# Separate staging buffer and split queues for the first front loads, and a re-ordered hand-over from the attention phase to the MLP phase

A Trainium2 kernel in raw Bass, reviewed for correctness before it was run.

## The reference

~~~python
import numpy as np
import jax
import jax.numpy as jnp
def _softmax(x, axis=-1):
    return jax.nn.softmax(x, axis=axis)
def _gelu(x):
    return jax.nn.gelu(x, approximate=True)
def _silu(x):
    return jax.nn.silu(x)
def _sigmoid(x):
    return jax.nn.sigmoid(x)
def _layernorm(x, axis=-1, eps=1e-05):
    m = jnp.mean(x, axis=axis, keepdims=True)
    v = jnp.var(x, axis=axis, keepdims=True)
    return (x - m) / jnp.sqrt(v + eps)
def _scatter_add(tgt, idx, src, axis=0):
    return tgt.at[idx].add(src)
def _segment_sum(src, seg, n):
    return jax.ops.segment_sum(src, seg, n)
kernel_name = 'mk_conv_seq_d1_conv_nhwc96_r2_b53883'
def setup_inputs(seed: int=0):
    np.random.seed(seed)
    _w = jnp.asarray
    def _rec_inputs():
        import jax
        import jax.numpy as jnp
        _gk = jax.random.key(seed)
        x = -0.0002221 + 1 * jax.random.normal(jax.random.fold_in(_gk, 1), (4, 128, 128, 48), jnp.float32)
        return x
    x = _rec_inputs()
    def _L0_conv_setup():
        import jax, jax.numpy as jnp
        import numpy as np
        B, H, W, C = (4, 128, 128, 48)
        WIN = 8
        HEADS = 3
        HD = C // HEADS
        SCALE = HD ** (-0.5)
        N = WIN * WIN
        HID = 4 * C
        def _rel_pos_index(w):
            coords = np.stack(np.meshgrid(np.arange(w), np.arange(w), indexing='ij')).reshape(2, -1)
            rel = coords[:, :, None] - coords[:, None, :]
            rel = rel.transpose(1, 2, 0).astype(np.int64)
            rel[:, :, 0] += w - 1
            rel[:, :, 1] += w - 1
            rel[:, :, 0] *= 2 * w - 1
            return jnp.asarray(rel.sum(-1))
        REL_IDX = _rel_pos_index(WIN)
        def layernorm(x, g, b, eps=1e-05):
            mu = jnp.mean(x, -1, keepdims=True)
            var = jnp.mean(jnp.square(x - mu), -1, keepdims=True)
            return (x - mu) * jax.lax.rsqrt(var + eps) * g + b
        key = jax.random.key(seed)
        ks = jax.random.split(key, 8)
        s = 0.02
        return {'x': jax.random.normal(ks[0], (B, H, W, C), jnp.float32), 'norm1_g': jnp.ones((C,), jnp.float32), 'norm1_b': jnp.zeros((C,), jnp.float32), 'qkv_w': jax.random.normal(ks[1], (C, 3 * C), jnp.float32) * s, 'qkv_b': jnp.zeros((3 * C,), jnp.float32), 'proj_w': jax.random.normal(ks[2], (C, C), jnp.float32) * s, 'proj_b': jnp.zeros((C,), jnp.float32), 'rel_bias_table': jax.random.normal(ks[3], ((2 * WIN - 1) ** 2, HEADS), jnp.float32) * s, 'norm2_g': jnp.ones((C,), jnp.float32), 'norm2_b': jnp.zeros((C,), jnp.float32), 'fc1_w': jax.random.normal(ks[4], (C, HID), jnp.float32) * s, 'fc1_b': jnp.zeros((HID,), jnp.float32), 'fc2_w': jax.random.normal(ks[5], (HID, C), jnp.float32) * s, 'fc2_b': jnp.zeros((C,), jnp.float32)}
    _L0_conv_all = _L0_conv_setup()
    _L0_conv_in = {k: v for k, v in _L0_conv_all.items() if k in ('norm1_g', 'norm1_b', 'qkv_w', 'qkv_b', 'proj_w', 'proj_b', 'rel_bias_table', 'norm2_g', 'norm2_b', 'fc1_w', 'fc1_b', 'fc2_w', 'fc2_b')}
    del _L0_conv_all
    return {'x': x, 'L0_conv_norm1_g': _L0_conv_in['norm1_g'], 'L0_conv_norm1_b': _L0_conv_in['norm1_b'], 'L0_conv_qkv_w': _L0_conv_in['qkv_w'], 'L0_conv_qkv_b': _L0_conv_in['qkv_b'], 'L0_conv_proj_w': _L0_conv_in['proj_w'], 'L0_conv_proj_b': _L0_conv_in['proj_b'], 'L0_conv_rel_bias_table': _L0_conv_in['rel_bias_table'], 'L0_conv_norm2_g': _L0_conv_in['norm2_g'], 'L0_conv_norm2_b': _L0_conv_in['norm2_b'], 'L0_conv_fc1_w': _L0_conv_in['fc1_w'], 'L0_conv_fc1_b': _L0_conv_in['fc1_b'], 'L0_conv_fc2_w': _L0_conv_in['fc2_w'], 'L0_conv_fc2_b': _L0_conv_in['fc2_b']}
def reference(x, L0_conv_norm1_g, L0_conv_norm1_b, L0_conv_qkv_w, L0_conv_qkv_b, L0_conv_proj_w, L0_conv_proj_b, L0_conv_rel_bias_table, L0_conv_norm2_g, L0_conv_norm2_b, L0_conv_fc1_w, L0_conv_fc1_b, L0_conv_fc2_w, L0_conv_fc2_b):
    import jax
    import jax.numpy as jnp
    def _L0_conv_ref(x, norm1_g, norm1_b, qkv_w, qkv_b, proj_w, proj_b, rel_bias_table, norm2_g, norm2_b, fc1_w, fc1_b, fc2_w, fc2_b):
        import jax, jax.numpy as jnp
        import numpy as np
        B, H, W, C = (4, 128, 128, 48)
        WIN = 8
        HEADS = 3
        HD = C // HEADS
        SCALE = HD ** (-0.5)
        N = WIN * WIN
        HID = 4 * C
        def _rel_pos_index(w):
            coords = np.stack(np.meshgrid(np.arange(w), np.arange(w), indexing='ij')).reshape(2, -1)
            rel = coords[:, :, None] - coords[:, None, :]
            rel = rel.transpose(1, 2, 0).astype(np.int64)
            rel[:, :, 0] += w - 1
            rel[:, :, 1] += w - 1
            rel[:, :, 0] *= 2 * w - 1
            return jnp.asarray(rel.sum(-1))
        REL_IDX = _rel_pos_index(WIN)
        def layernorm(x, g, b, eps=1e-05):
            mu = jnp.mean(x, -1, keepdims=True)
            var = jnp.mean(jnp.square(x - mu), -1, keepdims=True)
            return (x - mu) * jax.lax.rsqrt(var + eps) * g + b
        shortcut = x
        h = layernorm(x, norm1_g, norm1_b)
        hw = h.reshape(B, H // WIN, WIN, W // WIN, WIN, C)
        hw = hw.transpose(0, 1, 3, 2, 4, 5).reshape(-1, N, C)
        Bw = hw.shape[0]
        qkv = hw @ qkv_w + qkv_b
        qkv = qkv.reshape(Bw, N, 3, HEADS, HD)
        q = jnp.transpose(qkv[:, :, 0], (0, 2, 1, 3))
        k = jnp.transpose(qkv[:, :, 1], (0, 2, 1, 3))
        v = jnp.transpose(qkv[:, :, 2], (0, 2, 1, 3))
        attn = jnp.einsum('bhnd,bhmd->bhnm', q * SCALE, k)
        bias = rel_bias_table[REL_IDX].transpose(2, 0, 1)
        attn = jax.nn.softmax(attn + bias[None], axis=-1)
        out = jnp.einsum('bhnm,bhmd->bhnd', attn, v)
        out = out.transpose(0, 2, 1, 3).reshape(Bw, N, C)
        out = out @ proj_w + proj_b
        out = out.reshape(B, H // WIN, W // WIN, WIN, WIN, C)
        out = out.transpose(0, 1, 3, 2, 4, 5).reshape(B, H, W, C)
        x = shortcut + out
        h2 = layernorm(x, norm2_g, norm2_b)
        mlp = jax.nn.gelu(h2 @ fc1_w + fc1_b, approximate=False) @ fc2_w + fc2_b
        return x + mlp
    def _gn(v, G=32, eps=1e-05):
        B_, H_, W_, C_ = v.shape
        g = v.reshape(B_, H_, W_, G, C_ // G)
        m = jnp.mean(g, axis=(1, 2, 4), keepdims=True)
        s = jnp.var(g, axis=(1, 2, 4), keepdims=True)
        return ((g - m) / jnp.sqrt(s + eps)).reshape(v.shape)
    def _ln_c(v, eps=1e-06):
        m = jnp.mean(v, axis=-1, keepdims=True)
        s = jnp.var(v, axis=-1, keepdims=True)
        return (v - m) / jnp.sqrt(s + eps)
    def _ln_t(v, eps=1e-05):
        m = jnp.mean(v, axis=-1, keepdims=True)
        s = jnp.var(v, axis=-1, keepdims=True)
        return (v - m) / jnp.sqrt(s + eps)
    def _to_tokens(v):
        B_, H_, W_, C_ = v.shape
        return v.reshape(B_, H_ * W_, C_)
    def _from_tokens(t, like):
        return t.reshape(like.shape)
    x = _L0_conv_ref(x, L0_conv_norm1_g, L0_conv_norm1_b, L0_conv_qkv_w, L0_conv_qkv_b, L0_conv_proj_w, L0_conv_proj_b, L0_conv_rel_bias_table, L0_conv_norm2_g, L0_conv_norm2_b, L0_conv_fc1_w, L0_conv_fc1_b, L0_conv_fc2_w, L0_conv_fc2_b)
    return x
_drawn_inputs = setup_inputs
def setup_inputs(seed=0):
    import zlib
    import numpy as np
    out = dict(_drawn_inputs(seed))
    spreads = {'L0_conv_norm1_g': (1.0, 0.6),
     'L0_conv_norm1_b': (0.0, 0.8),
     'L0_conv_qkv_b': (0.0, 0.715),
     'L0_conv_proj_b': (0.0, 0.1),
     'L0_conv_norm2_g': (1.0, 0.6),
     'L0_conv_norm2_b': (0.0, 0.8),
     'L0_conv_fc1_b': (0.0, 0.447),
     'L0_conv_fc2_b': (0.0, 0.1)}
    factors = {'L0_conv_qkv_w': 8.0,
     'L0_conv_proj_w': 5.56,
     'L0_conv_rel_bias_table': 8.0,
     'L0_conv_fc1_w': 2.78}
    for name, (base, spread) in spreads.items():
        noise = np.random.default_rng([zlib.crc32(name.encode()), seed]).standard_normal(out[name].shape)
        drawn = base * np.exp(spread * noise) if base else spread * noise
        out[name] = jnp.asarray(drawn.astype(out[name].dtype))
    for name, factor in factors.items():
        out[name] = (out[name] * factor).astype(out[name].dtype)
    return out
~~~

## The kernel before

This version passed the check below.

Parts that the change does not touch are left out, as marked.

~~~python
from contextlib import ExitStack
import numpy as np
import concourse.bass as bass
from concourse import mybir
from concourse.alu_op_type import AluOpType as ALU
F32 = mybir.dt.float32
F32R = mybir.dt.float32r
ACT = mybir.ActivationFunctionType
AX = mybir.AxisListType
IMAGES, H, W, C = 4, 128, 128, 48
WIN = 8
TOK = WIN * WIN
HEADS = 3
HD = C // HEADS
HID = 4 * C
SCALE = HD ** -0.5
EPS = 1e-5
STRIPES = IMAGES * H // WIN
BATCHES = STRIPES // 2
QUADS = 8
HALF = 4
C2 = 2 * C
ROW = 2 * WIN * C
REL = 2 * WIN - 1
TABLE = REL * REL
CHUNKS = 2 * HID // 128
MIX = 2 * 2 * HD + 2
UNITS = 4
GROUPS = 2 * WIN
PAD = 64
def swin_block(nc, x, n1g, n1b, qkvw, qkvb, projw, projb, table, n2g, n2b, w1, b1, w2, b2, out):
    with ExitStack() as ctx:
        def sb(name, shape, dtype=F32):
            return ctx.enter_context(nc.sbuf_tensor(name, shape, dtype))
        def ps(name):
            return ctx.enter_context(nc.psum_tensor(name, [128, 512], F32))
        def sem(name):
            return ctx.enter_context(nc.semaphore(name))
        x_front = x.rearrange("m (s i) (a q bj) c -> (m s) q a i (bj c)", i=WIN, a=2, bj=2 * WIN)
        x_back = x.rearrange("m (s i) (a qb j) c -> (m s) a qb i (j c)", i=WIN, a=2, j=WIN)
        out_back = out.rearrange("m (s i) (a qb j) c -> (m s) a qb i (j c)", i=WIN, a=2, j=WIN)
        x2 = sb("x2", [128, BATCHES * ROW])
        x_in = sb("x_in", [128, ROW])
        stats = sb("stats", [128, GROUPS, 6])
        small = sb("small", [128, 8, GROUPS])
        rstd = sb("rstd", [128, GROUPS])
        minus_half = sb("minus_half", [128, GROUPS])
        fourth = sb("fourth", [128, GROUPS])
        centred = sb("centred", [128, GROUPS, C])
        normed = sb("normed", [128, WIN, C2])
        tokens_t = sb("tokens_t", [C2 + 1, QUADS, 2 * TOK])
        q_blocks = sb("q_blocks", [C2, 2, UNITS, 2, 2, TOK])
        k_blocks = sb("k_blocks", [C2, 2, UNITS, 2, HEADS, TOK])
# ... lines 54 to 82 left out
        window_gains = sb("window_gains", [C2, 2])
        pos_in = sb("pos_in", [TOK, HEADS, REL * (WIN - 1) + WIN])
        pos_all = sb("pos_all", [TOK, HEADS, WIN, WIN])
        pos = sb("pos", [128, HEADS * TOK])
        ident = sb("ident", [128, 128])
        flip = sb("flip", [TOK, 2, TOK])
        row_mask = sb("row_mask", [C2, HEADS, 2])
        q_mask = sb("q_mask", [C2, 2])
        scores_ps = [ps("scores_ps0"), ps("scores_ps1")]
        probs_t_ps = ps("probs_t_ps")
        mixed_ps = ps("mixed_ps")
        x_ps = [ps(f"x_ps{i}") for i in range(4)]
        turn2_ps = x_ps[1]
        fc1_ps = [x_ps[2], x_ps[0], probs_t_ps]
        fc2_ps = scores_ps
        zeroed = sem("zeroed")
        qkv_in = sem("qkv_in")
        table_in = sem("table_in")
        weights_in = sem("weights_in")
        qkv_ok = sem("qkv_ok")
        pos_ok = sem("pos_ok")
        pos_mm = sem("pos_mm")
        pos_ready = sem("pos_ready")
        weights_ok = sem("weights_ok")
        consts_made = sem("consts_made")
        pool_step = sem("pool_step")
        setup_dve = sem("setup_dve")
        blocks_zeroed = sem("blocks_zeroed")
        bias_mm = sem("bias_mm")
        x_loaded = sem("x_loaded")
        res_loaded = sem("res_loaded")
        stats_ok = sem("stats_ok")
        normed_ok = sem("normed_ok")
        small_step = sem("small_step")
        turned = sem("turned")
        tokens_ok = sem("tokens_ok")
        q_mm = sem("q_mm")
        k_mm = sem("k_mm")
        v_mm = sem("v_mm")
        q_ok = sem("q_ok")
        k_ok = sem("k_ok")
        v_ok = sem("v_ok")
        scores_mm = sem("scores_mm")
        biased_ok = sem("biased_ok")
        max_ok = sem("max_ok")
        lowered_ok = sem("lowered_ok")
# ... lines 129 to 151 left out
        QKV_DMAS, TABLE_DMAS, WEIGHT_DMAS = 6, WIN, 21
        SMALL_STEPS = 10
        FRONT_STEPS = 14
# ... lines 155 to 157 left out
        def batches(eng, body):
# ... lines 159 to 161 left out
            body(BATCHES - 1, False, True)
        def front_batches(eng, body):
            body(0, True, False, True)
            with eng.Fori(1, BATCHES - 2) as n:
# ... lines 166 to 176 left out
        def token_view(tokens, half):
            view = tokens.rearrange("c k (ai j) -> c j (k ai)", j=WIN)
            return view[:, HALF * half:HALF * half + HALF, :]
        block = ctx.enter_context(nc.Block())
        @block.sync
        def _(sp):
            def load_front(n):
                for k in range(QUADS):
                    sp.dma_start(x_in[2 * WIN * k:2 * WIN * k + 2 * WIN, :],
                                 x_front[2 * n + k // HALF, k % HALF]).then_inc(x_loaded, 16)
            load_front(0)
            sp.wait_ge(zeroed, 1)
            counts = {qkv_in: 0, table_in: 0, weights_in: 0}
            def load(dst, src, done):
                sp.dma_start(dst, src).then_inc(done, 16)
                counts[done] += 1
            def row(v):
                return v.rearrange("(o n) -> o n", o=1)
            def column(v):
                return v.rearrange("(n o) -> n o", o=1)
            def load_twice(dst, src, done):
                for b in range(2):
                    load(dst[C * b:C * b + C, :], src, done)
            load_twice(wqkv_in[:, :], qkvw, qkv_in)
            load_twice(gains[:, 0:1], column(n1g), qkv_in)
            load(shifts[0:C, C2:C2 + 1], column(n1b), qkv_in)
            load(bias_row[C2:C2 + 1, 0:3 * C], row(qkvb), qkv_in)
            for pi in range(WIN):
                load(pos_in[WIN * pi:WIN * pi + WIN, :, :], bass.AP(
                    table.tensor, REL * pi, [[1, WIN], [TABLE, HEADS], [1, REL * (WIN - 1) + WIN]]), table_in)
            for a in range(2):
                at = PAD * a
                load(wfc1_in[at:at + C, :], w1, weights_in)
                load(wfc1_in[at + C:at + C + 1, :], row(b1), weights_in)
                load(fc1_gain[at:at + C, :], column(n2g), weights_in)
                load(fc1_shift[:, at + C:at + C + 1], column(n2b), weights_in)
            for h in range(HEADS):
                for a in range(2):
                    at = HD * (2 * h + a)
                    load(wproj[at:at + HD, C * a:C * a + C], projw[HD * h:HD * h + HD, :], weights_in)
            for b in range(2):
                load(wproj[C2:C2 + 1, C * b:C * b + C], row(projb), weights_in)
                at = HID * b
                while at < HID * (b + 1):
                    end = min(HID * (b + 1), (at // 128 + 1) * 128)
                    load(wfc2[at % 128:at % 128 + end - at, at // 128, C * b:C * b + C],
                         w2[at - HID * b:end - HID * b, :], weights_in)
                    at = end
            load(fc2_bias[:, :], row(b2).to_broadcast([128, C]), weights_in)
            assert tuple(counts.values()) == (QKV_DMAS, TABLE_DMAS, WEIGHT_DMAS), counts
            sp.wait_ge(small_step, 10)
            load_front(1)
            def body(n, more):
                if more:
                    sp.wait_ge(small_step, FRONT_STEPS * (n + 1) + 10)
                    load_front(n + 2)
                wait(sp, x2_ok, 2 * n)
                for s in range(2):
                    for a in range(2):
                        sp.dma_start(x2[64 * s:64 * s + 64, bass.ds(n * ROW + a * (ROW // 2), ROW // 2)],
                                     x_back[2 * n + s, a]).then_inc(res_loaded, 16)
            body(0, True)
            with sp.Fori(1, BATCHES - 2) as n:
                body(n, True)
            body(BATCHES - 2, False)
            body(BATCHES - 1, False)
            with sp.Fori(0, BATCHES) as n:
                sp.wait_ge(out_ok, 2 * n + 2)
                for s in range(2):
                    for a in range(2):
                        sp.dma_start(out_back[2 * n + s, a],
                                     x2[64 * s:64 * s + 64, bass.ds(n * ROW + a * (ROW // 2), ROW // 2)]
                                     ).then_inc(stored, 16)
            sp.wait_ge(stored, 64 * BATCHES)
        def norm_sums(pool, done, step):
            mean_even, mean_odd, sq_even, sq_odd = (stats[:, :, f] for f in (1, 4, 2, 5))
            total, gap, squares, gap2, mean, scaled, quarter, variance = (small[:, f, :] for f in range(8))
            pool.tensor_tensor(total, mean_even, mean_odd, ALU.add).then_inc(step, 1)
            pool.tensor_tensor(gap, mean_even, mean_odd, ALU.subtract).then_inc(step, 1)
            pool.tensor_tensor(squares, sq_even, sq_odd, ALU.add).then_inc(step, 1)
            pool.wait_ge(step, done + 3)
            pool.tensor_tensor(gap2, gap, gap, ALU.mult).then_inc(step, 1)
            pool.tensor_scalar(mean, total, 0.5, None, ALU.mult).then_inc(step, 1)
            pool.tensor_scalar(scaled, squares, 1.0 / C, EPS, ALU.mult, ALU.add).then_inc(step, 1)
            pool.wait_ge(step, done + 6)
            pool.tensor_tensor(quarter, gap2, fourth[:, :], ALU.mult).then_inc(step, 1)
            pool.wait_ge(step, done + 7)
            pool.tensor_tensor(variance, scaled, quarter, ALU.add).then_inc(step, 1)
        def centre(pool, source, groups, step):
            pool.tensor_tensor(centred[:, groups, :], source[:, groups, :], broadcast(small[:, 4, groups], 2, C),
                               ALU.subtract).then_inc(step, 1)
# ... lines 268 to 276 left out
        def _(pool):
# ... lines 278 to 299 left out
            pool.affine_select(out=window_mask[:, :], in_=window_mask[:, :], compare_op=ALU.is_ge, fill=0.0,
                               base=C - 1, pattern=[[C, 2]], channel_multiplier=-1)
            pool.affine_select(out=row_mask[:, :, :], in_=row_mask[:, :, :], compare_op=ALU.is_ge, fill=0.0,
                               base=HD - 1, pattern=[[2 * HD, HEADS], [HD, 2]], channel_multiplier=-1
                               ).then_inc(consts_made, 1)
            x_groups = x_in[:, :].rearrange("p (g c) -> p g c", c=C)
            def front_sums(n):
                pool.wait_ge(stats_ok, n + 1)
                norm_sums(pool, FRONT_STEPS * n, small_step)
            def front_centre(n):
                for w in range(2):
                    centre(pool, x_groups, slice(WIN * w, WIN * w + WIN), small_step)
                pool.wait_ge(small_step, FRONT_STEPS * n + 8)
            def front_root(half, w):
                at = WIN * w + HALF * half
                root(pool, slice(at, at + HALF), small_step)
            def front_scale(n, half):
                pool.wait_ge(small_step, FRONT_STEPS * n + 12 + 2 * half)
                wait(pool, turned, 2 * n - 1 + half)
                scale_half(pool, half, normed[:, :, :].rearrange("p j (w c) -> p w j c", w=2)).then_inc(normed_ok, 1)
            def back_groups(n):
# ... lines 321 to 330 left out
            def back_scale(n, half):
                wait(pool, turned2, 2 * n - 1 + half)
                target = normed2[:, :, :, 0:C].rearrange("p j w c -> p w j c")
                scale_half(pool, half, target).then_inc(normed2_ok, 1)
            def lower(g, k):
                wait(pool, max_ok, g + 1)
                wait(pool, probs_ok, g - 1)
                pool.tensor_tensor(lowered[:, k % 2, :, :], biased[:, k % 2, :, :],
                                   broadcast(row_top[:, k % 2, :], 2, TOK), ALU.subtract).then_inc(lowered_ok, 1)
            front_sums(0)
            front_centre(0)
            for half in range(2):
                front_root(half, 0)
                front_root(half, 1)
                front_scale(0, half)
            def body(n, first, last, more):
                for k in range(QUADS):
                    lower(QUADS * n + k, k)
                    if first and k == 1:
                        front_sums(1)
                        front_centre(1)
                    if k == (2 if first else 0) and not last:
                        front_root(0, 0)
                        front_root(0, 1)
                    if k == (2 if first else 1) and not last:
                        front_root(1, 0)
                        front_root(1, 1)
                    if k == (3 if first else 2) and not last:
                        front_scale(n + 1, 0)
                        front_scale(n + 1, 1)
                    if k == 6 and more:
                        front_sums(n + 2)
                    if k == 7 and more:
                        front_centre(n + 2)
                    if last and k == 2:
                        back_sums(0)
                        back_centre(0)
                    if last and k == 3:
                        back_root(0)
                    if last and k in (4, 5):
                        back_scale(0, k - 4)
            front_batches(pool, body)
# ... lines 373 to 381 left out
        def _(pe):
# ... lines 383 to 388 left out
            def project_q(bank, part):
                pe.matmul(bank[0:C2, :], wqkv[:, 0:C2], group_tokens(part), start=True, stop=True).then_inc(q_mm, 1)
            def project_k(bank, part):
                pe.matmul(bank[0:C2, :], wqkv[:, C2:2 * C2], group_tokens(part), start=True, stop=True).then_inc(k_mm, 1)
            def project_v(bank, part):
                for u in range(UNITS):
# ... lines 395 to 410 left out
            def mix(k):
# ... lines 412 to 416 left out
                mm.then_inc(mixed_mm, 1)
            def turn_heads(bank, part):
                for u in range(UNITS):
                    mm = pe.transpose(bank[0:C2, 128 * u:128 * u + 128], heads[:, part, u, :], ident[:, :])
                mm.then_inc(heads_turned, 1)
            def project_heads(bank, half):
                for m in range(HALF):
                    mm = pe.matmul(bank[:, C2 * m:C2 * m + C2], heads_t[:, HALF * half + m, :], wproj[:, :],
                                   start=True, stop=True)
                mm.then_inc(proj_mm, 1)
            def turn_tokens2(half):
                for m in range(HALF):
                    mm = pe.transpose(turn2_ps[:, 128 * m:128 * m + 128],
                                      normed2[:, HALF * half + m, :, :].rearrange("p w c -> p (w c)"), ident[:, :])
                mm.then_inc(turned2, 1)
            def fc1_chunk(r, half, chunk):
                wait(pe, hidden_ok, CHUNKS * (r - 1) + chunk + 1)
                bank = fc1_ps[chunk][:, :]
                pe.matmul(bank, wfc1_low[:, 128 * chunk:128 * chunk + 128], tokens2_high[:, half, :],
# ... lines 436 to 449 left out
            def fill(n, k, first, last):
                if k == 0:
                    wait(pe, x2_ok, 2 * n - 2)
                    project_q(x_ps[0], 1)
                    if not first:
                        wait(pe, heads_ok, 4 * n - 2)
                        turn_heads(x_ps[1], 0)
                if k == 1:
# ... lines 458 to 461 left out
                if k == 3:
                    if not first:
                        wait(pe, k_ok, 2 * n + 2)
                        wait(pe, heads_ok, 4 * n)
                        turn_heads(x_ps[2], 1)
                    if not last:
                        wait(pe, q_ok, 2 * n + 2)
                        wait(pe, normed_ok, 2 * n + 3)
                        turn_tokens(0)
                        wait(pe, heads_t_ok, 2 * n - 1)
                        wait(pe, normed_ok, 2 * n + 4)
                        turn_tokens(1)
                if k == 4:
# ... lines 475 to 479 left out
                    else:
                        wait(pe, heads_t_ok, 2 * n)
                        project_heads(x_ps[3], 0)
                if k == 5:
# ... lines 484 to 486 left out
                    else:
# ... lines 488 to 490 left out
                        project_k(x_ps[2], 0)
                if k == 6 and not first:
                    project_heads(x_ps[0], 1)
                if k == 7:
                    if last:
                        wait(pe, tokens2_t_ok, 1)
                        wait(pe, tokens2_block_ok, 1)
                        fc1_chunk(0, 0, 0)
                        wait(pe, x2_ok, 2 * n)
                        fc1_chunk(0, 0, 1)
                        wait(pe, normed2_ok, 2)
                        turn_tokens2(1)
                    else:
                        if first:
                            wait(pe, weights_ok, 1)
                        wait(pe, x2_ok, 2 * n - 1)
                        project_v(x_ps[3], 0)
            def turn_probs_of(u, k):
                wait(pe, probs_ok, u + 1)
                wait(pe, probs_t_ok, u)
                turn_probs(k)
            def body(n, first, last):
                s0 = QUADS * n
                for k in range(QUADS):
                    if k % UNITS == 0:
                        wait(pe, q_ok, 2 * n + k // UNITS + 1)
                        wait(pe, k_ok, 2 * n + k // UNITS + 1)
                    wait(pe, biased_ok, s0 + k - 1)
                    scores(k)
                    if not (first and k < 2):
                        turn_probs_of(s0 + k - 2, k)
                    fill(n, k, first, last)
                    if not (first and k < 2):
                        wait(pe, probs_t_ok, s0 + k - 1)
                        if k % 2 == 0:
                            wait(pe, heads_ok, 4 * n + k // 2 - 1)
                        if k == 2:
                            wait(pe, v_ok, 2 * n + 1)
# ... lines 529 to 539 left out
            project_q(x_ps[1], 0)
            project_k(x_ps[2], 0)
            project_v(x_ps[3], 0)
            pe.wait_ge(pos_ok, 1)
            pe.matmul(probs_t_ps[:, 0:HEADS * TOK], flip[:, :, :].rearrange("p b q -> p (b q)"),
                      pos_all[:, :, :, :].rearrange("p h i j -> p (h i j)"), start=True, stop=True).then_inc(pos_mm, 1)
            batches(pe, body)
            total = QUADS * BATCHES
            turn_probs_of(total - 2, 0)
            pe.wait_ge(x2_ok, 2 * BATCHES - 3)
            pe.wait_ge(heads_ok, total // 2 - 2)
            turn_heads(x_ps[3], 0)
            pe.wait_ge(probs_t_ok, total - 1)
            pe.wait_ge(heads_ok, total // 2 - 1)
            mix(QUADS - 2)
            turn_probs_of(total - 1, 1)
            pe.wait_ge(probs_t_ok, total)
            mix(QUADS - 1)
            fc1_chunk(0, 0, CHUNKS - 1)
            pe.wait_ge(heads_ok, total // 2)
            turn_heads(mixed_ps, 1)
            pe.wait_ge(tokens2_t_ok, 2)
            pe.wait_ge(tokens2_block_ok, 2)
            pe.wait_ge(heads_t_ok, 2 * BATCHES)
            project_heads(x_ps[3], 0)
            project_heads(mixed_ps, 1)
            def fc1(r, half):
                for chunk in range(CHUNKS):
                    fc1_chunk(r, half, chunk)
            def back(n, first, last):
                for half in range(2):
                    r = 2 * n + half
                    if first and half == 0:
                        continue
                    wait(pe, tokens2_t_ok, r + 1)
                    wait(pe, tokens2_block_ok, r + 1)
                    if first:
                        fc1(r, half)
                    if not (last and half == 1):
                        wait(pe, normed2_ok, r + 2)
                        turn_tokens2(1 - half)
                    if not first:
                        fc1(r, half)
                    wait(pe, hidden_ok, CHUNKS * r)
                    fc2(1 - half)
            batches(pe, back)
            pe.wait_ge(hidden_ok, CHUNKS * 2 * BATCHES)
            pe.wait_ge(out_ok, 2 * BATCHES - 2)
            fc2(1)
        @block.scalar
        def _(act):
            def tokens_out(half):
                source = x_ps[half][0:C2, :].rearrange("c (j t) -> c j t", j=HALF)
                act.activation(token_view(tokens_t[0:C2, :, :], half), source, ACT.Copy).then_inc(tokens_ok, 1)
            def probs_t_out():
                act.activation(probs_t[:, :, :], probs_t_ps[:, 0:HEADS * 128].rearrange("p (h q) -> p h q", h=HEADS),
                               ACT.Copy).then_inc(probs_t_ok, 1)
            def k_out(part):
# ... lines 598 to 609 left out
            def exp(k):
                act.activation(probs[:, k % 2, :, :, :].rearrange("p h a t -> p a h t"),
                               lowered[:, k % 2, :, :].rearrange("p (a h) t -> p a h t", a=2), ACT.Exp).then_inc(probs_ok, 1)
            def exp_of(g, k):
                wait(act, lowered_ok, g + 1)
                exp(k)
            def tokens2_out(half):
                act.activation(tokens2_high[:, half, :], turn2_ps[:, :], ACT.Copy).then_inc(tokens2_block_ok, 1)
                for a in range(2):
                    rows = slice(PAD * a, PAD * a + PAD)
                    act.activation(tokens2_both[rows, half, a, :], turn2_ps[rows, :], ACT.Copy).then_inc(tokens2_high_ok, 1)
            def heads_out(bank, part):
                at = 2 * WIN * UNITS * part
                act.activation(heads_t[0:C2, :, at:at + 2 * WIN * UNITS],
                               bank[0:C2, :].rearrange("c (ubi j) -> c j ubi", j=WIN), ACT.Copy).then_inc(heads_t_ok, 1)
            def body(n, first, last):
                s0 = QUADS * n
                for k in range(QUADS):
# ... lines 628 to 635 left out
                    if k == 1 and not first:
                        wait(act, heads_turned, 2 * n - 1)
                        heads_out(x_ps[1], 0)
                    if k == 2:
                        wait(act, k_mm, 2 * n + 2)
                        k_out(1)
                    if k == 3:
                        wait(act, v_mm, 2 * n + 2)
                        v_out(1)
                        if not first:
                            wait(act, heads_turned, 2 * n)
                            heads_out(x_ps[2], 1)
                    if k == 4 and not last:
                        for half in range(2):
                            wait(act, turned, 2 * n + 3 + half)
                            tokens_out(half)
                    if k == 6:
                        if last:
                            wait(act, turned2, 1)
                            tokens2_out(0)
                        else:
                            wait(act, k_mm, 2 * n + 3)
                            k_out(0)
            act.wait_ge(consts_made, 1)
            act.activation(heads_t[C2:C2 + 1, :, :], broadcast(ident[C2:C2 + 1, :], 1, WIN), ACT.Copy, bias=1.0,
                           scale=0.0)
            for half in range(2):
                act.wait_ge(turned, half + 1)
                tokens_out(half)
            act.wait_ge(blocks_zeroed, 1)
            act.wait_ge(k_mm, 1)
            k_out(0)
            batches(act, body)
            total = QUADS * BATCHES
            exp_of(total - 1, QUADS - 1)
            act.wait_ge(probs_turned, total - 1)
            probs_t_out()
            act.wait_ge(heads_turned, 2 * BATCHES - 1)
            heads_out(x_ps[3], 0)
            act.wait_ge(probs_turned, total)
            probs_t_out()
            act.wait_ge(turned2, 2)
            tokens2_out(1)
            act.wait_ge(heads_turned, 2 * BATCHES)
            heads_out(mixed_ps, 1)
            def back(n, first, last):
                for half in range(2):
                    r = 2 * n + half
                    if not (first and half == 0) and not (last and half == 1):
                        wait(act, turned2, r + 2)
                        tokens2_out(1 - half)
                    for chunk in range(CHUNKS):
                        wait(act, fc1_mm, CHUNKS * r + chunk + 1)
                        act.activation(hidden[:, half, chunk, :], fc1_ps[chunk][:, :], ACT.Gelu
                                       ).then_inc(hidden_ok, 1)
            batches(act, back)
        @block.vector
        def _(dve):
            def take_stats(source, groups):
                for group in groups:
                    ins = dve.bn_stats(stats[:, group, :], source[:, group, :])
                return ins
            x_groups = x_in[:, :].rearrange("p (g c) -> p g c", c=C)
            def stats_back(n, part):
                return take_stats(x2_batch(n).rearrange("p a j c -> p (a j) c"), range(8 * part, 8 * part + 8))
            dve.wait_ge(x_loaded, 16 * QUADS)
            take_stats(x_groups, range(GROUPS)).then_inc(stats_ok, 1)
            dve.memset(k_blocks[:, :, :, :, :, :], 0.0)
            dve.memset(v_blocks[:, :, :, :, :], 0.0).then_inc(setup_dve, 1)
# ... lines 705 to 759 left out
            def top(g, k):
                rows = scores_ps[k % 2][:, 0:2 * HEADS * TOK]
                wait(dve, lowered_ok, g - 1)
                dve.tensor_tensor(biased[:, k % 2, :, :].rearrange("p (a h) t -> p a (h t)", a=2),
                                  rows.rearrange("p (a n) -> p a n", a=2), broadcast(pos[:, :], 1, 2), ALU.add
                                  ).then_inc(biased_ok, 1)
                dve.wait_ge(biased_ok, g + 1)
                dve.tensor_reduce(row_top[:, k % 2, :], biased[:, k % 2, :, :], AX.X, ALU.max).then_inc(max_ok, 1)
            def normalise(pair, part, at):
# ... lines 769 to 771 left out
                for b in range(2):
                    rows = slice(TOK * b, TOK * b + TOK)
                    own = mixed[rows, :, 2 * HD * b:2 * HD * b + 2 * HD].rearrange("p uh (a d) -> p uh a d", a=2)
                    ins = dve.tensor_tensor(
                        heads[rows, part, at:at + 2, :].rearrange("p u (h a d) -> p (u h) a d", h=HEADS, a=2), own,
                        broadcast(inv_sum[rows, :, :], 3, HD), ALU.mult)
                ins.then_inc(heads_ok, 1)
            def tokens2_rest(r, half):
                for a in range(2):
                    own, other = slice(PAD * a, PAD * a + PAD), slice(PAD * (1 - a), PAD * (2 - a))
                    wait(dve, tokens2_high_ok, 2 * r + a + 1)
                    ins = dve.tensor_tensor(tokens2_both[other, half, a, :], turn2_ps[own, :],
                                            tokens2_both[own, half, a, :].bitcast(F32), ALU.subtract)
                ins.then_inc(tokens2_t_ok, 1)
            def add_proj(n, bank, half):
                tokens = x2_half(n, half)
                dve.wait_ge(proj_mm, 2 * n + half + 1)
                dve.tensor_tensor(tokens, bank[:, 0:HALF * C2].rearrange("p (j a c) -> p j a c", j=HALF, a=2),
                                  tokens, ALU.add).then_inc(x2_ok, 1)
            def stats_front(n, part):
                if part == 0:
                    wait(dve, small_step, FRONT_STEPS * (n - 1) + 3)
                    wait(dve, x_loaded, 16 * QUADS * (n + 1))
                ins = take_stats(x_groups, range(WIN * part, WIN * part + WIN))
                if part == 1:
                    ins.then_inc(stats_ok, 1)
            def body(n, first, last, more):
                s0 = QUADS * n
                for k in range(QUADS):
                    if k % 2 == 0 and not (first and k < 4):
                        if k % UNITS == 0:
                            wait(dve, heads_turned, 2 * n - 2 + k // UNITS)
                        wait(dve, mixed_mm, s0 + k - 2)
                        normalise(4 * n + k // 2 - 2, 1 - k // UNITS, k % UNITS)
                    wait(dve, scores_mm, s0 + k + 1)
                    top(s0 + k, k)
                    if first and k < 2:
                        stats_front(1, k)
                    if k == 1:
                        wait(dve, q_mm, 2 * n + 2)
                        q_out(x_ps[0], 1)
                    if last and k in (1, 4):
                        if k == 1:
                            dve.wait_ge(small_step, FRONT_STEPS * (BATCHES - 1) + 3)
                        else:
                            dve.wait_ge(small2_step, 3)
                        dve.wait_ge(x2_ok, 2 * (k // 4) + 2)
                        stats_back(k // 4, 0)
                        stats_back(k // 4, 1).then_inc(stats2_ok, 1)
                    if more and k in (4, 5):
                        stats_front(n + 2, k - 4)
                    if k == 5 and not first:
                        dve.wait_ge(res_loaded, 64 * n)
                        add_proj(n - 1, x_ps[3], 0)
                    if k == 5 and first:
                        other_weights()
                    if k == 6:
                        if last:
                            tokens2_rest(0, 0)
                        else:
                            wait(dve, q_mm, 2 * n + 3)
                            q_out(x_ps[1], 0)
                    if k == 7 and not first:
                        add_proj(n - 1, x_ps[0], 1)
            dve.wait_ge(pos_mm, 1)
            dve.tensor_copy(pos[:, :], probs_t_ps[:, 0:HEADS * TOK]).then_inc(pos_ready, 1)
            dve.wait_ge(q_mm, 1)
            q_out(x_ps[1], 0)
            dve.wait_ge(pos_ready, 1)
            front_batches(dve, body)
            total = QUADS * BATCHES
            dve.wait_ge(heads_turned, 2 * BATCHES - 2)
            dve.wait_ge(mixed_mm, total - 2)
            normalise(total // 2 - 2, 1, 0)
            tokens2_rest(1, 1)
            dve.wait_ge(mixed_mm, total)
            normalise(total // 2 - 1, 1, 2)
            dve.wait_ge(small2_step, SMALL_STEPS + 3)
            stats_back(2, 0)
            stats_back(2, 1).then_inc(stats2_ok, 1)
            dve.wait_ge(res_loaded, 64 * BATCHES)
            add_proj(BATCHES - 1, x_ps[3], 0)
            add_proj(BATCHES - 1, mixed_ps, 1)
            def add_mlp(n, half):
                tokens = x2_half(n, half)
                dve.tensor_tensor(tokens, fc2_ps[half][:, 0:HALF * C2].rearrange("p (j a c) -> p j a c", j=HALF, a=2),
                                  tokens, ALU.add).then_inc(out_ok, 1)
            def back(n, first, last, more):
                for half in range(2):
                    r = 2 * n + half
                    if not (first and half == 0) and not (last and half == 1):
                        tokens2_rest(r + 1, 1 - half)
                    if half == 0 and more and not first:
                        wait(dve, small2_step, SMALL_STEPS * (n + 1) + 3)
                        stats_back(n + 2, 0)
                        stats_back(n + 2, 1).then_inc(stats2_ok, 1)
                    if half == 1:
                        wait(dve, normed2_ok, 2 * n + 2)
                        residual = x2_batch(n).rearrange("p a j c -> p (a j) c")
                        dve.tensor_tensor(residual, residual, broadcast(fc2_bias[:, :], 1, GROUPS),
                                          ALU.add).then_inc(biased2_ok, 1)
                    if not (first and half == 0):
                        if half == 1:
                            wait(dve, biased2_ok, n + 1)
                        wait(dve, fc2_mm, r)
                        add_mlp(n if half else n - 1, 1 - half)
            front_batches(dve, back)
            dve.wait_ge(fc2_mm, 2 * BATCHES)
            add_mlp(BATCHES - 1, 1)
_P = "L0_conv_"
_INS = ["x"] + [_P + n for n in ("norm1_g", "norm1_b", "qkv_w", "qkv_b", "proj_w", "proj_b", "rel_bias_table",
                                 "norm2_g", "norm2_b", "fc1_w", "fc1_b", "fc2_w", "fc2_b")]
def kernel(**inputs):
    import concourse.bacc as bacc
    from concourse.bass_utils import run_bass_kernel_spmd
    nc = bacc.Bacc("TRN2", target_bir_lowering=False, num_devices=1)
    arrays, args = {}, []
    for name in _INS:
# ... lines 890 to 894 left out
        args.append(nc.dram_tensor(f"in_{name}", a.shape, mybir.dt.from_np(a.dtype), kind="ExternalInput").ap())
    args.append(nc.dram_tensor("out", (IMAGES, H, W, C), F32, kind="ExternalOutput").ap())
# ... lines 897 to 900 left out
~~~

## The change

The change shortens the start and the middle of the kernel. Batch 0 is loaded half from the SP queue and half from the ACT queue. Batch 1 gets its own buffer `x_second`, so its statistics and centring are finished before the attention loop begins, and batch 2 can be fetched into `x_in` as soon as batch 0 is centred. At the hand-over, the last batch's head transposes move to the freed score banks and the third fc1 chunk moves to `x_ps[3]`. The last projection then runs after the first fc2, in `mixed_ps` and `probs_t_ps`, so that MLP work starts before the last attention output is finished.

~~~diff
--- before.py
+++ after.py
@@ -40,8 +40,9 @@
         x_back = x.rearrange("m (s i) (a qb j) c -> (m s) a qb i (j c)", i=WIN, a=2, j=WIN)
         out_back = out.rearrange("m (s i) (a qb j) c -> (m s) a qb i (j c)", i=WIN, a=2, j=WIN)
         x2 = sb("x2", [128, BATCHES * ROW])
         x_in = sb("x_in", [128, ROW])
+        x_second = sb("x_second", [128, ROW])
         stats = sb("stats", [128, GROUPS, 6])
         small = sb("small", [128, 8, GROUPS])
         rstd = sb("rstd", [128, GROUPS])
         minus_half = sb("minus_half", [128, GROUPS])
@@ -92,9 +93,9 @@
         probs_t_ps = ps("probs_t_ps")
         mixed_ps = ps("mixed_ps")
         x_ps = [ps(f"x_ps{i}") for i in range(4)]
         turn2_ps = x_ps[1]
-        fc1_ps = [x_ps[2], x_ps[0], probs_t_ps]
+        fc1_ps = [x_ps[2], x_ps[0], x_ps[3]]
         fc2_ps = scores_ps
         zeroed = sem("zeroed")
         qkv_in = sem("qkv_in")
         table_in = sem("table_in")
@@ -109,8 +110,9 @@
         setup_dve = sem("setup_dve")
         blocks_zeroed = sem("blocks_zeroed")
         bias_mm = sem("bias_mm")
         x_loaded = sem("x_loaded")
+        second_loaded = sem("second_loaded")
         res_loaded = sem("res_loaded")
         stats_ok = sem("stats_ok")
         normed_ok = sem("normed_ok")
         small_step = sem("small_step")
@@ -183,9 +185,10 @@
             def load_front(n):
                 for k in range(QUADS):
                     sp.dma_start(x_in[2 * WIN * k:2 * WIN * k + 2 * WIN, :],
                                  x_front[2 * n + k // HALF, k % HALF]).then_inc(x_loaded, 16)
-            load_front(0)
+            for k in range(HALF):
+                sp.dma_start(x_in[2 * WIN * k:2 * WIN * k + 2 * WIN, :], x_front[0, k]).then_inc(x_loaded, 16)
             sp.wait_ge(zeroed, 1)
             counts = {qkv_in: 0, table_in: 0, weights_in: 0}
             def load(dst, src, done):
                 sp.dma_start(dst, src).then_inc(done, 16)
@@ -203,8 +206,11 @@
             load(bias_row[C2:C2 + 1, 0:3 * C], row(qkvb), qkv_in)
             for pi in range(WIN):
                 load(pos_in[WIN * pi:WIN * pi + WIN, :, :], bass.AP(
                     table.tensor, REL * pi, [[1, WIN], [TABLE, HEADS], [1, REL * (WIN - 1) + WIN]]), table_in)
+            for k in range(QUADS):
+                sp.dma_start(x_second[2 * WIN * k:2 * WIN * k + 2 * WIN, :],
+                             x_front[2 + k // HALF, k % HALF]).then_inc(second_loaded, 16)
             for a in range(2):
                 at = PAD * a
                 load(wfc1_in[at:at + C, :], w1, weights_in)
                 load(wfc1_in[at + C:at + C + 1, :], row(b1), weights_in)
@@ -223,13 +229,11 @@
                          w2[at - HID * b:end - HID * b, :], weights_in)
                     at = end
             load(fc2_bias[:, :], row(b2).to_broadcast([128, C]), weights_in)
             assert tuple(counts.values()) == (QKV_DMAS, TABLE_DMAS, WEIGHT_DMAS), counts
-            sp.wait_ge(small_step, 10)
-            load_front(1)
             def body(n, more):
                 if more:
-                    sp.wait_ge(small_step, FRONT_STEPS * (n + 1) + 10)
+                    sp.wait_ge(small_step, 10 if isinstance(n, int) else FRONT_STEPS * (n + 1) + 10)
                     load_front(n + 2)
                 wait(sp, x2_ok, 2 * n)
                 for s in range(2):
                     for a in range(2):
@@ -305,11 +309,11 @@
             x_groups = x_in[:, :].rearrange("p (g c) -> p g c", c=C)
             def front_sums(n):
                 pool.wait_ge(stats_ok, n + 1)
                 norm_sums(pool, FRONT_STEPS * n, small_step)
-            def front_centre(n):
+            def front_centre(n, source=x_groups):
                 for w in range(2):
-                    centre(pool, x_groups, slice(WIN * w, WIN * w + WIN), small_step)
+                    centre(pool, source, slice(WIN * w, WIN * w + WIN), small_step)
                 pool.wait_ge(small_step, FRONT_STEPS * n + 8)
             def front_root(half, w):
                 at = WIN * w + HALF * half
                 root(pool, slice(at, at + HALF), small_step)
@@ -342,21 +346,20 @@
             for half in range(2):
                 front_root(half, 0)
                 front_root(half, 1)
                 front_scale(0, half)
+            front_sums(1)
+            front_centre(1, x_second[:, :].rearrange("p (g c) -> p g c", c=C))
             def body(n, first, last, more):
                 for k in range(QUADS):
                     lower(QUADS * n + k, k)
-                    if first and k == 1:
-                        front_sums(1)
-                        front_centre(1)
-                    if k == (2 if first else 0) and not last:
+                    if k == 0 and not last:
                         front_root(0, 0)
                         front_root(0, 1)
-                    if k == (2 if first else 1) and not last:
+                    if k == 1 and not last:
                         front_root(1, 0)
                         front_root(1, 1)
-                    if k == (3 if first else 2) and not last:
+                    if k == 2 and not last:
                         front_scale(n + 1, 0)
                         front_scale(n + 1, 1)
                     if k == 6 and more:
                         front_sums(n + 2)
@@ -497,8 +500,9 @@
                         wait(pe, tokens2_block_ok, 1)
                         fc1_chunk(0, 0, 0)
                         wait(pe, x2_ok, 2 * n)
                         fc1_chunk(0, 0, 1)
+                        fc1_chunk(0, 0, 2)
                         wait(pe, normed2_ok, 2)
                         turn_tokens2(1)
                     else:
                         if first:
@@ -545,25 +549,17 @@
                       pos_all[:, :, :, :].rearrange("p h i j -> p (h i j)"), start=True, stop=True).then_inc(pos_mm, 1)
             batches(pe, body)
             total = QUADS * BATCHES
             turn_probs_of(total - 2, 0)
-            pe.wait_ge(x2_ok, 2 * BATCHES - 3)
+            pe.wait_ge(biased_ok, total - 1)
             pe.wait_ge(heads_ok, total // 2 - 2)
-            turn_heads(x_ps[3], 0)
+            turn_heads(scores_ps[0], 0)
             pe.wait_ge(probs_t_ok, total - 1)
             pe.wait_ge(heads_ok, total // 2 - 1)
             mix(QUADS - 2)
             turn_probs_of(total - 1, 1)
             pe.wait_ge(probs_t_ok, total)
             mix(QUADS - 1)
-            fc1_chunk(0, 0, CHUNKS - 1)
-            pe.wait_ge(heads_ok, total // 2)
-            turn_heads(mixed_ps, 1)
-            pe.wait_ge(tokens2_t_ok, 2)
-            pe.wait_ge(tokens2_block_ok, 2)
-            pe.wait_ge(heads_t_ok, 2 * BATCHES)
-            project_heads(x_ps[3], 0)
-            project_heads(mixed_ps, 1)
             def fc1(r, half):
                 for chunk in range(CHUNKS):
                     fc1_chunk(r, half, chunk)
             def back(n, first, last):
@@ -574,15 +570,23 @@
                     wait(pe, tokens2_t_ok, r + 1)
                     wait(pe, tokens2_block_ok, r + 1)
                     if first:
                         fc1(r, half)
+                        pe.wait_ge(biased_ok, total)
+                        pe.wait_ge(heads_ok, total // 2)
+                        turn_heads(scores_ps[1], 1)
                     if not (last and half == 1):
                         wait(pe, normed2_ok, r + 2)
                         turn_tokens2(1 - half)
                     if not first:
                         fc1(r, half)
                     wait(pe, hidden_ok, CHUNKS * r)
+                    if first:
+                        pe.wait_ge(heads_t_ok, 2 * BATCHES)
                     fc2(1 - half)
+                    if first:
+                        project_heads(mixed_ps, 0)
+                        project_heads(probs_t_ps, 1)
             batches(pe, back)
             pe.wait_ge(hidden_ok, CHUNKS * 2 * BATCHES)
             pe.wait_ge(out_ok, 2 * BATCHES - 2)
             fc2(1)
@@ -655,8 +659,10 @@
                             tokens2_out(0)
                         else:
                             wait(act, k_mm, 2 * n + 3)
                             k_out(0)
+            for k in range(HALF, QUADS):
+                act.dma_start(x_in[2 * WIN * k:2 * WIN * k + 2 * WIN, :], x_front[1, k % HALF]).then_inc(x_loaded, 16)
             act.wait_ge(consts_made, 1)
             act.activation(heads_t[C2:C2 + 1, :, :], broadcast(ident[C2:C2 + 1, :], 1, WIN), ACT.Copy, bias=1.0,
                            scale=0.0)
             for half in range(2):
@@ -666,22 +672,23 @@
             act.wait_ge(k_mm, 1)
             k_out(0)
             batches(act, body)
             total = QUADS * BATCHES
-            exp_of(total - 1, QUADS - 1)
             act.wait_ge(probs_turned, total - 1)
             probs_t_out()
+            exp_of(total - 1, QUADS - 1)
+            act.wait_ge(turned2, 2)
+            tokens2_out(1)
             act.wait_ge(heads_turned, 2 * BATCHES - 1)
-            heads_out(x_ps[3], 0)
+            heads_out(scores_ps[0], 0)
             act.wait_ge(probs_turned, total)
             probs_t_out()
-            act.wait_ge(turned2, 2)
-            tokens2_out(1)
-            act.wait_ge(heads_turned, 2 * BATCHES)
-            heads_out(mixed_ps, 1)
             def back(n, first, last):
                 for half in range(2):
                     r = 2 * n + half
+                    if first and half == 1:
+                        act.wait_ge(heads_turned, 2 * BATCHES)
+                        heads_out(scores_ps[1], 1)
                     if not (first and half == 0) and not (last and half == 1):
                         wait(act, turned2, r + 2)
                         tokens2_out(1 - half)
                     for chunk in range(CHUNKS):
@@ -790,9 +797,9 @@
                                   tokens, ALU.add).then_inc(x2_ok, 1)
             def stats_front(n, part):
                 if part == 0:
                     wait(dve, small_step, FRONT_STEPS * (n - 1) + 3)
-                    wait(dve, x_loaded, 16 * QUADS * (n + 1))
+                    wait(dve, x_loaded, 16 * QUADS * n)
                 ins = take_stats(x_groups, range(WIN * part, WIN * part + WIN))
                 if part == 1:
                     ins.then_inc(stats_ok, 1)
             def body(n, first, last, more):
@@ -804,10 +811,8 @@
                         wait(dve, mixed_mm, s0 + k - 2)
                         normalise(4 * n + k // 2 - 2, 1 - k // UNITS, k % UNITS)
                     wait(dve, scores_mm, s0 + k + 1)
                     top(s0 + k, k)
-                    if first and k < 2:
-                        stats_front(1, k)
                     if k == 1:
                         wait(dve, q_mm, 2 * n + 2)
                         q_out(x_ps[0], 1)
                     if last and k in (1, 4):
@@ -832,8 +837,11 @@
                             wait(dve, q_mm, 2 * n + 3)
                             q_out(x_ps[1], 0)
                     if k == 7 and not first:
                         add_proj(n - 1, x_ps[0], 1)
+            dve.wait_ge(small_step, 3)
+            dve.wait_ge(second_loaded, 16 * QUADS)
+            take_stats(x_second[:, :].rearrange("p (g c) -> p g c", c=C), range(GROUPS)).then_inc(stats_ok, 1)
             dve.wait_ge(pos_mm, 1)
             dve.tensor_copy(pos[:, :], probs_t_ps[:, 0:HEADS * TOK]).then_inc(pos_ready, 1)
             dve.wait_ge(q_mm, 1)
             q_out(x_ps[1], 0)
@@ -848,11 +856,8 @@
             normalise(total // 2 - 1, 1, 2)
             dve.wait_ge(small2_step, SMALL_STEPS + 3)
             stats_back(2, 0)
             stats_back(2, 1).then_inc(stats2_ok, 1)
-            dve.wait_ge(res_loaded, 64 * BATCHES)
-            add_proj(BATCHES - 1, x_ps[3], 0)
-            add_proj(BATCHES - 1, mixed_ps, 1)
             def add_mlp(n, half):
                 tokens = x2_half(n, half)
                 dve.tensor_tensor(tokens, fc2_ps[half][:, 0:HALF * C2].rearrange("p (j a c) -> p j a c", j=HALF, a=2),
                                   tokens, ALU.add).then_inc(out_ok, 1)
@@ -874,9 +879,17 @@
                         if half == 1:
                             wait(dve, biased2_ok, n + 1)
                         wait(dve, fc2_mm, r)
                         add_mlp(n if half else n - 1, 1 - half)
-            front_batches(dve, back)
+            back(0, True, False, True)
+            dve.wait_ge(res_loaded, 64 * BATCHES)
+            add_proj(BATCHES - 1, mixed_ps, 0)
+            add_proj(BATCHES - 1, probs_t_ps, 1)
+            dve.wait_ge(x2_ok, 2 * BATCHES)
+            with dve.Fori(1, BATCHES - 2) as n:
+                back(n, False, False, True)
+            back(BATCHES - 2, False, False, False)
+            back(BATCHES - 1, False, True, False)
             dve.wait_ge(fc2_mm, 2 * BATCHES)
             add_mlp(BATCHES - 1, 1)
 _P = "L0_conv_"
 _INS = ["x"] + [_P + n for n in ("norm1_g", "norm1_b", "qkv_w", "qkv_b", "proj_w", "proj_b", "rel_bias_table",
~~~

## The check

The check is the build for the chip, then a run in the instruction-level simulator with its race detector on. The run must end, and the outputs must be finite and agree with the reference within bounds. The ways it can end:

A. it passes
B. a data race: two accesses to the same memory (SBUF, PSUM or DRAM) that nothing orders, a PSUM bank conflict among them
C. a semaphore race: a wait that different increments can meet, or an increment or clear that is not ordered with a wait and can change what the wait sees
D. deadlock or hang: instructions wait on each other for ever, whether the build finds the cycle, the simulator stops, or the run times out
E. NaN or inf turns up in an output or on the way
F. wrong values: finite, but they differ from the reference by more than the check allows
G. a read of memory that was never written or still holds another tile's data, or an access out of bounds
H. the build refuses the kernel: no space, an operand or instruction that the hardware rules do not allow, or a check of the builder such as low-precision accumulation
I. the chip stops the program with an error

## The review, before the run

**Front loads (32 batches).** Batch 0 adds 4×16 to `x_loaded` from SP and 4×16 from ACT. The first DVE wait, `16 * QUADS` = 128, therefore needs all eight DMAs. Batch 1 counts on `second_loaded`. Batch m≥2 brings `x_loaded` to 128·m, which matches `wait(dve, x_loaded, 16 * QUADS * n)`.

SP refills `x_in` for batch 2 at `small_step` 10. Batch 0 has eight sum steps and two centres, so every read of `x_in` is done by then. In the loop, n=1 waits for 38, which is the centre of batch 2. Only `body(0, True)` has an int `n` together with `more`. The indices `x_front[1, k % HALF]` and `x_front[2 + k // HALF, k % HALF]` are right.

**`stats`, `small`, `centred`, `rstd`.** DVE overwrites `stats` for batch 1 after `small_step` 3, when Pool has read it. The batch 2 statistics wait for 17.

`front_centre(1)` overwrites `centred` soon after `front_scale(0, 1)` read it. The waits for 17, 20 and 21 inside `norm_sums` are met by later Pool instructions, so the earlier reads are complete. `rstd` is rewritten only after `lower`, which waits for `max_ok` and so follows `normed_ok`. Root and scale counts for batch 1 (26, 28) agree with 14+12 and 14+14.

Pool now waits for `stats_ok` 2 before its loop. DVE produces that before `pos_mm`, right behind its waits for `small_step` 3 and SP's loads, and the earlier waits in its stream need nothing that Pool issues after this wait. There is no cycle.

**fc1 chunk 2 in `x_ps[3]`.** Its last reader is `add_proj(30, x_ps[3], 0)`, which makes `x2_ok` 61. PE has already waited for 62 before chunk 1. Later rounds use the `hidden_ok` wait, and ACT reads through the same `fc1_ps` list.

**Score banks.** Quad 254 sits in `scores_ps[0]` and its read makes `biased_ok` 255 = `total - 1`. Quad 255 sits in `scores_ps[1]` and makes 256 = `total`. Both are waited for before the head transposes. `fc2(0)` writes `scores_ps[0]` after `heads_t_ok` 64, when both `heads_out` calls have read their banks. `fc2(1)` comes later still.

**`mixed_ps` and `probs_t_ps`.** `normalise(127)` gives `heads_ok` 128, waited for before the second `turn_heads`. The last `probs_t_out` gives `probs_t_ok` 256, waited for before `mix(7)`. Nothing else uses these banks afterwards. DVE waits for `proj_mm` 63 and 64.

**Order at the hand-over.**
- ACT's `probs_t_out(254)` needs `probs_turned` 255, hence `exp(254)` but not `exp(255)`, so swapping them is safe.
- `tokens2_out(1)` needs `turned2` 2, which PE issues in the last fill.
- ACT's three Gelus release `fc1(1, 1)`; PE then turns heads part 1 to `heads_turned` 64.
- ACT writes `heads_t` and only then waits for `turned2` 3. PE issues that transpose before it waits for `heads_t_ok` 64.
- DVE's `back(0, …)` needs `fc2_mm` 1, which PE issues before the projections; `add_proj` follows. No loop closes.

**x2 of batch 31.** `dve.wait_ge(x2_ok, 2 * BATCHES)` precedes the loop that runs `stats_back(31)` at n=29. The hand-written DVE sequence covers 0, 1–29, 30 and 31 once each, with `more` false for the last two. fc2 banks are still freed through `tokens2_t_ok`, incremented after the preceding `add_mlp`.

**Uninitialised reads and numerics.** `x_second` is filled in all 128 partitions. `turn_heads` fills all 512 columns that `heads_out` reads. The arithmetic is unchanged.

**Space.** `x_second` adds 3 KiB per partition. With `x2` at 96 KiB and the hidden tiles estimated from their use, the total is near 198 KiB. The Trainium skill's SBUF page gives about 208 KiB usable on trn2. This estimate rests on lines not shown.

The least trusted place is the hand-over, where banks change owner across three engines; the SBUF total is second. The first closes on the visible numbers; the second is an estimate.

A 84%, B 6%, C 2%, D 3%, E 0.5%, F 1%, G 0.5%, H 3%, I 0%.
Forecast: A.

## The result

The version passed the check. It also gave the right result on a Trainium2 chip.

## Which parts matter

Each of these was run through the same check:

- the change without its part at lines 558 to 585 (from `fc1_chunk(0, 0, CHUNKS - 1)`) of the kernel before: failed with a data race ("PsumBankConflict: PSUM bank conflict (core 0): PE WRITE(x_ps3) and the earlier Activation READ(x_ps3) both use PSUM bank 7, partitions 0-31, and nothing orders them: the earlier instruction is Activation instruction #973 and engine PE is only synchronized with Activation instructions through #970. Two engines may not access one 2048-byte PSUM bank within the same 32-partition quadrant at the same time, reads included and whether or not their bytes overlap (here partitions 0-127 on Activation and 0-127 on PE): the bank is one single-ported RAM per partiti")
- the change without its part at lines 659 to 794 (from `act.wait_ge(consts_made, 1)`) of the kernel before: deadlocked ("DeadlockException: Deadlock detected! / simulate(): machine quiescent with 47 timeline(s) still parked — deadlock: /   core 0 I-101: parked on SemWait { wait: SyncWait { sync_type: semaphore, id: 119, ant_name: Some("small_step"), wait_mode: sem_ge_imm, wait_value: Some(10), wait_reg: None }, receive_overhead_ns: 0 }")

## Why

**Batch 0 split over two queues.** SP adds 4×16 = 64 to `x_loaded` and ACT's new `act.dma_start(...)` lines add another 64. DVE's first wait, `dve.wait_ge(x_loaded, 16 * QUADS)`, needs 128 and so needs all eight DMAs. No other load can fill that count, because `load_front(2)` stands behind `small_step` 10, and Pool reaches 10 only after `stats_ok` 1.

The run without lines 659 to 794 removes ACT's half, and it deadlocks. In code order, DVE's wait for 128 comes before the `take_stats` that makes `stats_ok` 1. Pool's `front_sums(0)` waits for that value before its first `small_step`. On SP the wait for `small_step` 10 comes before `load_front(2)`, the next source of `x_loaded`. So DVE holds 64 and waits on SP, SP waits on Pool, and Pool waits on DVE. The printed message shows the wait on `small_step` with value 10. The same run also restores ACT's old hand-over and the old `n + 1` in `stats_front`, but it stops before either is reached and says nothing about them.

**Batch 1 in its own buffer.** `x_second` is loaded once, under `second_loaded`, and read after 128. Batch 1 no longer counts in `x_loaded`, so batch 2 needs 256, and `wait(dve, x_loaded, 16 * QUADS * n)` asks for exactly that. With the old `n + 1`, batch 2 would wait for 384. The load that brings 384 waits for `small_step` 38, the end of batch 2's own centring, so it would hang (not run alone). `dve.wait_ge(small_step, 3)` keeps the batch 1 statistics from overwriting `stats` while Pool still reads batch 0's.

**Chunk 2 in `x_ps[3]`.** The bank's last DVE reader is `add_proj(30, x_ps[3], 0)`, which makes `x2_ok` 61. PE passes `wait(pe, x2_ok, 2 * n)`, that is 62 at n = 31, before chunks 1 and 2. Later rounds wait for `hidden_ok` 3(r−1)+3.

The run without lines 558 to 585 keeps the old `fc1_chunk(0, 0, CHUNKS - 1)` after the last `mix` as well as the new call in `fill`. The guard inside `fc1_chunk` is then 3·(−1)+3 = 0 and holds nothing back, so the second write can meet the Gelu that reads the first. The tool names a PE write and an Activation read of `x_ps3`. Its gap from #970 to #973 fits `probs_t_out` followed by three Gelus, if waits carry no number; that mapping is inferred.

**Score banks lent to the head transposes.** `biased_ok` 255 shows that quad 254 has left `scores_ps[0]`, and 256 shows that quad 255 has left `scores_ps[1]`. Before `fc2(0)` reuses `scores_ps[0]`, `pe.wait_ge(heads_t_ok, 2 * BATCHES)` shows that ACT has read both banks. For `scores_ps[0]` alone, `wait(pe, hidden_ok, CHUNKS * r)`, here 3, already comes after `heads_out(scores_ps[0], 0)` in ACT's order. The wait for 64 is the visible one that covers `heads_out(scores_ps[1], 1)`, whose part of `heads_t` the projections read (not run without it).

**Last projection in `mixed_ps` and `probs_t_ps`.** `heads_ok` 128 frees the first and `probs_t_ok` 256 the second. Chunk 2 no longer uses `probs_t_ps`.

**No cycle at the hand-over.** PE issues the transpose for `turned2` 3 before it waits for `heads_t_ok` 64, and ACT makes 64 before it waits for `turned2` 3. PE issues `fc2(0)` before the projections, and DVE's `back(0, True, False, True)` consumes it before `add_proj`. `dve.wait_ge(x2_ok, 2 * BATCHES)` precedes the loop whose n = 29 trip reads batch 31.

**Not settled.** Each run reverts a whole region, so no single wait is shown to be needed. The SBUF total and several waits lie in lines left out; the pass covers them without showing their margin.

## On a chip

The result states that this version also gave the right output on a Trainium2 chip, so a first run is not open. How much timing margin the bank hand-overs have there is not shown; the Trainium skill's page on PSUM says that a collision between two engines on one bank and quadrant raises an error and mostly spoils reads, so these orders must hold at every timing.

## The review in hindsight

The forecast was right. What decided it was counting ownership of each bank at the hand-over: `x2_ok` 61 against the wait for 62 for `x_ps[3]`, `biased_ok` 255 and 256 for the score banks, and `heads_ok` 128 with `probs_t_ok` 256 for the two projection banks. It then walked the three engines in stream order and found no cycle. The count of 64 + 64 for batch 0 is the one that the deadlocked run confirms, and the bank named as the first hand-over item, `x_ps[3]`, is the one in the race report.

One small gap is real. For `x_loaded` the review matched totals but did not say why a later batch's loads cannot fill an earlier batch's count. The gates in the SP body, `small_step` 10, 38 and the later ones of the same form, close that; the review named 10 and 38 for the refill of `x_in`. The SBUF figure was an estimate, and the review marked it as resting on lines not shown.

## What to carry to other kernels

When a load is split over two queues or moved to a buffer and semaphore of its own, recount every wait on the old semaphore, including those of later batches; the run without ACT's half left 64 where 128 was awaited and deadlocked. When a PSUM bank gets a new role, move every writer and reader of both roles together and find the wait that separates the last old reader from the first new writer. Evaluate guards such as `CHUNKS * (r - 1) + chunk + 1` at the first round, where the number can be zero and protect nothing.
